# A change to a kernel

A Trainium2 kernel in raw Bass. Each change is traced through the code before it is run; then its result is given, and at the end why.

## The inputs

From the reference program:

~~~python
kernel_name = 'mk_conv_seq_d1_conv_nhwc512_a6ee92'
_drawn_inputs = setup_inputs
def setup_inputs(seed: int = 0):
    np.random.seed(seed)
    _w = jnp.asarray
    def _rec_inputs():
        import jax
        import jax.numpy as jnp
        _gk = jax.random.key(seed)
        x = 7.22e-05 + 1 * jax.random.normal(jax.random.fold_in(_gk, 1), (16, 32, 32, 512), jnp.float32)
        return x
    x = _rec_inputs()
    def _L0_conv_setup():
        import jax, jax.numpy as jnp
        import numpy as np
        N_HEADS = 8
        D_HEAD = 64
        SCALE = D_HEAD ** (-0.5)
        key = jax.random.key(seed)
        k1, k2, k3 = jax.random.split(key, 3)
        B, H, W, C = (16, 32, 32, 512)
        ft = jax.random.normal(k1, (B, H, W, C), dtype=jnp.float32)
        w_qkv = jax.random.normal(k2, (C, N_HEADS * D_HEAD * 3), dtype=jnp.float32) * C ** (-0.5)
        b_qkv = jnp.zeros((N_HEADS * D_HEAD * 3,), dtype=jnp.float32)
        w_out = jax.random.normal(k3, (N_HEADS * D_HEAD, C), dtype=jnp.float32) * (N_HEADS * D_HEAD) ** (-0.5)
        b_out = jnp.zeros((C,), dtype=jnp.float32)
        return {'ft': ft, 'w_qkv': w_qkv, 'b_qkv': b_qkv, 'w_out': w_out, 'b_out': b_out}
    _L0_conv_all = _L0_conv_setup()
    _L0_conv_in = {k: v for k, v in _L0_conv_all.items() if k in ('w_qkv', 'b_qkv', 'w_out', 'b_out', )}
    del _L0_conv_all
    return {
        "x": x,
        "L0_conv_w_qkv": _L0_conv_in["w_qkv"],
        "L0_conv_b_qkv": _L0_conv_in["b_qkv"],
        "L0_conv_w_out": _L0_conv_in["w_out"],
        "L0_conv_b_out": _L0_conv_in["b_out"],
    }
def setup_inputs(seed=0):
    import zlib
    import numpy as np
    out = dict(_drawn_inputs(seed))
    spreads = {'L0_conv_b_qkv': (0.0, 0.1), 'L0_conv_b_out': (0.0, 0.1)}
    factors = {}
    for name, (base, spread) in spreads.items():
        noise = np.random.default_rng([zlib.crc32(name.encode()), seed]).standard_normal(out[name].shape)
        drawn = base * np.exp(spread * noise) if base else spread * noise
        out[name] = jnp.asarray(drawn.astype(out[name].dtype))
    for name, factor in factors.items():
        out[name] = (out[name] * factor).astype(out[name].dtype)
    return out
~~~

## The kernel

This version passes the check below. Parts that the changes do not touch are left out, as marked.

~~~python
import math
from contextlib import ExitStack
import concourse.bass as bass
from concourse import mybir
P = 128
BATCH, HEIGHT, WIDTH, CH = 16, 32, 32, 512
TOKENS = HEIGHT * WIDTH
HEADS, DIM = 8, 64
SCALE = DIM ** -0.5
PROB_BIAS = 8 * math.log(2)
QKV = 3 * DIM
TOKEN_TILES = TOKENS // P
CH_TILES = CH // P
HALF = 512
HALVES = TOKENS // HALF
Q_TILES = HALF // P
UNITS = HEADS * HALVES
UNIT = 4
STEPS = UNITS * UNIT
KEYS_PER_STEP = 2
X_SLOTS, Y_SLOTS, O_SLOTS, HI_SLOTS, LO_SLOTS = 3, 3, 3, 4, 2
W_PARTS, X_PARTS = 4, HALVES * CH_TILES
V_GROUP = HEADS // 2
V_WIDTH = 2 * DIM + 2
PV_W = DIM + 1
SCORE_BANKS, PV_BANK, RING_BANKS, FILL_BANKS = (0, 1, 2), 6, (4, 5), (3, 7)
SCORE_TILES = STEPS * KEYS_PER_STEP
TERMS = 3 * CH_TILES
FIRST_SLOT, LAST_SLOT, BEGIN_SLOT = -17, STEPS + 39, -8
X_SPLIT_SLOT = (-17, -16, -15, -15, -14, -13, -12, -11)
O_TRANSPOSE_SLOT = (62, 64, 65, 67, 68, 69, 70, 72)
PROJECT_PARTS = (((66, 0, TERMS),), ((67, 0, TERMS),), ((68, 0, TERMS),), ((69, 0, TERMS),), ((71, 0, TERMS),),
                 ((74, 0, 6), (76, 6, TERMS)), ((99, 0, 6), (100, 6, TERMS)), ((103, 0, TERMS),))
V_SLOT = ((-13, -12, -11, -9, -6, -5, -4, -3), (11, 15, 18, 20, 23, 26, 28, 31))
Y_BIAS_SLOT = (54, 56, 58, 67, 69, 71, 73, 76)
FIRST_V_SLOT = (-6, -5, -5, -4, -4, -3, -1, 0)
LAST_O_TRANSPOSE_SLOT = (62, 62, 62, 64, 66, 66, 67, 68)
# ... lines 38 to 43 stand in the diff
        return [(begin + half, 0, TERMS)]
    if half == 1:
        return [(begin, 0, 6), (begin + 1, 6, TERMS)]
    if h == 2:
        return [(begin - 2, 0, TERMS)]
    return [(begin - 3, 0, 4), (begin - 2, 4, TERMS)]
MAX_TILES = (((0,), (1,)), ((2,), (3,)), ((4, 5), (6,)), ((7,), ()))
def v_slot(b, group, t):
    return FIRST_V_SLOT[t] if b == 0 and group == 0 else V_SLOT[group][t]
def project_parts(b, t):
    return ((LAST_PROJECT_SLOT[t], 0, TERMS),) if b == BATCH - 1 else PROJECT_PARTS[t]
def fills_of_slot(b, c):
    parts = []
    for h in range(HEADS):
        for half in range(HALVES):
            parts += [(("qk", h, half), first, last) for at, first, last in qk_parts(b, h, half) if at == c]
# ... lines 60 to 65 stand in the diff
def ring_early(c):
    u, at = divmod(c + 5, UNIT)
    return [("row_max", u, n // 2, n % 2) for n in MAX_TILES[at][0]] if 0 <= u < UNITS else []
def ring_late(c):
    u, at = divmod(c + 5, UNIT)
    if not 0 <= u < UNITS:
        return []
    return [("row_max", u, n // 2, n % 2) for n in MAX_TILES[at][1]] + ([("shift", u)] if at == 3 else [])
def transposes_of_slot(b, c):
    slot = LAST_O_TRANSPOSE_SLOT if b == BATCH - 1 else O_TRANSPOSE_SLOT
    return [("o_transpose", t) for t in range(TOKEN_TILES) if slot[t] == c]
def y_biases_of_slot(b, c):
    slot = LAST_Y_BIAS_SLOT if b == BATCH - 1 else Y_BIAS_SLOT
    return [t for t in range(TOKEN_TILES) if slot[t] == c]
def x_splits_of_slot(c):
    return [n for n in range(X_PARTS) if X_SPLIT_SLOT[n] == c]
CANONICAL = range(FIRST_SLOT, LAST_SLOT + 1)
def rank(w):
    kind = w[0]
    if kind == "row_max":
        return (w[1] * Q_TILES + w[2]) * HALVES + w[3]
    if kind == "qk":
        return w[1] * HALVES + w[2]
    if kind == "v":
# ... lines 90 to 96 stand in the diff
        for c in CANONICAL:
            begun += [((STEPS * b + c, phase, b, n), b, w) for phase, work in enumerate(of_slot(b, c)) for n, w in enumerate(work)]
    return [(b, w) for _, b, w in sorted(begun)]
RING_ORDER = in_order(lambda b, c: (ring_early(c), ring_late(c)))
# ... lines 101 to 107 stand in the diff
    for b, (w, first, last, c) in FILL_PIECES:
        if first == 0:
            banks[b, w] = min(FILL_BANKS, key=lambda k: free[k])
        free[banks[b, w]] = STEPS * b + c + (EMPTIED_AFTER[w[0]] if last == TERMS else STEPS)
    return banks
BANK_OF = banks_in_turn()
def before_in_bank():
    found, latest = {}, {}
    for order in (RING_ORDER, FILL_ORDER):
        for work in order:
            bank = BANK_OF[work]
            if bank in latest:
                found[work] = latest[bank]
            latest[bank] = work
# ... lines 122 to 131 left out
SLOTS = [(g, [b for b in range(BATCH) if FIRST_SLOT <= g - STEPS * b <= LAST_SLOT + 2])
         for g in range(BEGIN_SLOT, STEPS * (BATCH - 1) + max(LAST_PROJECT_SLOT) + 3)]
def is_step(g):
    return 0 <= g < STEPS * BATCH
def attention_block(nc: bass.Bass, x, xT, w_qkv, b_qkv, w_out, b_out, out):
# ... lines 137 to 140 left out
    with ExitStack() as ctx:
        def sb(name, shape, dt):
            return ctx.enter_context(nc.sbuf_tensor(name, shape, dt))
        def sem(name):
            return ctx.enter_context(nc.semaphore(name))
        wqkv_hi = sb("wqkv_hi", [P, CH_TILES, HEADS * QKV], f32r)
        wqkv_lo = sb("wqkv_lo", [P, CH_TILES, HEADS * QKV], f32r)
        wout_hi = sb("wout_hi", [P, CH_TILES, CH], f32r)
        wout_lo = sb("wout_lo", [P, CH_TILES, CH], f32r)
        xT_hi = sb("xT_hi", [P, CH_TILES, TOKENS], f32r)
        xT_lo = sb("xT_lo", [P, CH_TILES, TOKENS], f32r)
        oT_hi = sb("oT_hi", [P, O_SLOTS, CH_TILES, P], f32r)
        oT_lo = sb("oT_lo", [P, O_SLOTS, CH_TILES, P], f32r)
        x_in = sb("x_in", [P, X_SLOTS, HALF], f32)
        o_heads = sb("o_heads", [P, TOKEN_TILES, CH], f32)
        v_parts = sb("v_parts", [P, TOKEN_TILES, HEADS, V_WIDTH], f16)
        k_lo_hi = sb("k_lo_hi", [P, 2, TOKENS], f32r)
        k_shift = sb("k_shift", [P, 2, TOKENS], f32r)
        q_hi_hi = sb("q_hi_hi", [P, 2, TOKENS], f32r)
        q_shift = sb("q_shift", [P, 2, TOKENS], f32r)
        p_full = sb("p_full", [P, 2, KEYS_PER_STEP, HALF], f32)
        p_hi = sb("p_hi", [P, HI_SLOTS, KEYS_PER_STEP, HALF], f16)
        p_lo = sb("p_lo", [P, LO_SLOTS, KEYS_PER_STEP, HALF], f16)
# ... lines 164 to 166 left out
        v_bias = sb("v_bias", [P, CH_TILES], f32)
        out_bias = sb("out_bias", [P, CH], f32)
        max_parts = sb("max_parts", [P, 2, Q_TILES, 2], f32)
        row_max = sb("row_max", [P, 2, Q_TILES], f32)
        prob_bias = sb("prob_bias", [P, 1], f32)
        inv_sum = sb("inv_sum", [P, Q_TILES], f32)
        stage = o_heads
        zeros = oT_hi[:, 1, 0, :].bitcast(f32)
        bias_hi, bias_lo = oT_hi[:, 0, :, :], oT_lo[:, 0, :, :]
        psum = ctx.enter_context(nc.psum_tensor("psum", [P, 8, HALF], f32))
        pv = psum[:, PV_BANK, 0:Q_TILES * PV_W].rearrange("p (t e) -> p t e", e=PV_W)
        def bank(b, w):
# ... lines 179 to 194 stand in the diff
        y_biased = sem("y_biased")
        ready = {kind: sem(f"{kind}_ready") for kind in PER_BATCH}
        hi_done = {kind: sem(f"{kind}_hi_done") for kind in ("qk", "v", "o_transpose")}
        q_hi_done = sem("q_hi_done")
        k_lo_done = sem("k_lo_done")
        x_hi_done = sem("x_hi_done")
        x_lo_done = sem("x_lo_done")
        first_x_lo_done = sem("first_x_lo_done")
        done = {kind: sem(f"{kind}_done") for kind in PER_BATCH}
        max_joined = sem("max_joined")
        k_shift_ready = [sem(f"k_shift_ready{k}") for k in range(HALVES)]
        q_hi_hi_ready = [sem(f"q_hi_hi_ready{k}") for k in range(HALVES)]
        scores_ready = sem("scores_ready")
        exp_done = sem("exp_done")
        p_lo_ready = [sem(f"p_lo_ready{k}") for k in range(2)]
        DVE, POOL = False, True
        pv_done = sem("pv_done")
# ... lines 212 to 217 stand in the diff
        def wait(engine, semaphore, n):
            if n > 0:
                engine.wait_ge(semaphore, n)
        def wait_work(engine, signal, b, w):
            wait(engine, signal[w[0]], b * PER_BATCH[w[0]] + rank(w) + 1)
        def wait_low(engine, g):
            wait(engine, p_lo_ready[on_pool(g)], low_parts(g))
        def weight_part(part, c):
            if part < 3:
                return wqkv_hi[:, c, part * HALF:(part + 1) * HALF], wqkv_lo[:, c, part * HALF:(part + 1) * HALF]
            return wout_hi[:, c, :], wout_lo[:, c, :]
        def stage_slot(part, c):
            return (part * CH_TILES + c) % TOKEN_TILES
        def x_part(n):
            half, c = divmod(n, CH_TILES)
            cols = slice(half * HALF, (half + 1) * HALF)
            return xT_hi[:, c, cols], xT_lo[:, c, cols]
        def x_stage(b, n):
            if b == 0:
                return p_full[:, n // 2, n % 2, :] if n < CH_TILES else (y_tile[:, n - CH_TILES, :] if n < CH_TILES + Y_SLOTS
                                                                         else x_in[:, X_SLOTS - 1, :])
            return x_in[:, x_number(b, n) % X_SLOTS, :]
# ... lines 240 to 243 left out
                return y_tile[:, t % LAST_Y_SLOTS, :]
            return y_tile[:, t % Y_SLOTS, :]
        def x_free(engine, b, n):
            if b > 0:
                wait_work(engine, ready, b - 1, ("qk", HEADS - 1, n // CH_TILES))
        def x_number(b, n):
# ... lines 250 to 256 stand in the diff
        @block.sync
# ... lines 258 to 295 stand in the diff
                sp.dma_start(q_hi_hi[DIM:P, h % 2, cols].bitcast(f32),
                             q_hi_hi[0:DIM, h % 2, cols].bitcast(f32)).then_inc(q_hi_hi_ready[half], 16)
                wait_work(sp, hi_done, b, ("qk", h, half))
                sp.dma_start(k_shift[DIM:P, h % 2, cols].bitcast(f32),
                             k_lo_hi[DIM:P, h % 2, cols].bitcast(f32)).then_inc(k_shift_ready[half], 16)
            def y_load(b, t):
                if b == BATCH - 1 and t >= LAST_Y_SLOTS:
                    wait(sp, y_stored[t - LAST_Y_SLOTS], 16 * (b + 1))
                elif b == BATCH - 1 and t >= Y_SLOTS:
                    wait(sp, x_lo_done, (BATCH - 1) * X_PARTS)
                elif t >= Y_SLOTS:
                    wait(sp, y_stored[t - Y_SLOTS], 16 * (b + 1))
                else:
                    wait(sp, y_stored[max(u for u in range(TOKEN_TILES) if u % Y_SLOTS == t)], 16 * b)
                sp.dma_start(y_place(b, t), x_tok[b, t * P:(t + 1) * P, :]).then_inc(y_loaded[t], 16)
            def y_store(b, t):
                wait_work(sp, done, b, ("project", t))
                sp.dma_start(out_tok[b, t * P:(t + 1) * P, :], y_place(b, t)).then_inc(y_stored[t], 16)
            for g, batches in SLOTS:
                for b in batches:
                    c = g - STEPS * b
# ... lines 317 to 322 stand in the diff
                            x_load(*divmod(ahead, X_PARTS))
                    for t in range(TOKEN_TILES):
                        if ("project", t) in completed_in_slot(b, c):
                            y_store(b, t)
                            if t + Y_SLOTS < TOKEN_TILES and b < BATCH - 1:
                                y_load(b, t + Y_SLOTS)
                            if b == BATCH - 1 and t + LAST_Y_SLOTS < TOKEN_TILES:
                                y_load(b, t + LAST_Y_SLOTS)
                        if t < (LAST_Y_SLOTS if b == BATCH - 1 else Y_SLOTS) and t in y_biases_of_slot(b, c + 3):
                            y_load(b, t)
            for t in range(TOKEN_TILES):
                sp.wait_ge(y_stored[t], 16 * BATCH)
        @block.gpsimd
        def _(pool):
            nc.gpsimd.memset(identity[:, :], 0.0).then_inc(consts_ready, 1)
# ... lines 338 to 343 stand in the diff
                nc.gpsimd.tensor_tensor(lo, x_stage(b, n), hi.bitcast(f32),
                                        ALU.subtract).then_inc(x_lo_done, 1)
            def step_lo(g):
                wait(pool, exp_done, KEYS_PER_STEP * (g + 1))
                wait(pool, pv_done, g + 1 - LO_SLOTS)
                nc.gpsimd.tensor_tensor(p_lo[:, g % LO_SLOTS, :, :], p_full[:, g % 2, :, :],
# ... lines 350 to 356 stand in the diff
            for g, batches in SLOTS:
                if is_step(g) and on_pool(g):
                    step_lo(g)
                for b in batches:
                    if b > 0:
                        for n in x_splits_of_slot(g - STEPS * b):
                            x_lo(b, n)
                    for t in y_biases_of_slot(b, g - STEPS * b):
                        y_bias(b, t)
        @block.tensor
# ... lines 367 to 381 stand in the diff
            def three_terms(a_hi, a_lo, b_hi, b_lo):
                return [pair for c in range(CH_TILES) for pair in
                        ((a_hi(c), b_hi(c)), (a_hi(c), b_lo(c)), (a_lo(c), b_hi(c)))]
            def terms_of(w):
                if w[0] == "qk":
                    toks = slice(w[2] * HALF, (w[2] + 1) * HALF)
                    cols = slice(w[1] * QKV, w[1] * QKV + 2 * DIM)
                    return three_terms(lambda c: wqkv_hi[:, c, cols], lambda c: wqkv_lo[:, c, cols],
                                       lambda c: xT_hi[:, c, toks], lambda c: xT_lo[:, c, toks])
                if w[0] == "v":
                    toks = slice(w[2] * P, (w[2] + 1) * P)
                    heads = slice(w[1] * V_GROUP, (w[1] + 1) * V_GROUP)
                    def v_cols(weights):
# ... lines 395 to 400 stand in the diff
            def weights_for(w):
                last_col = {"qk": w[1] * QKV + 2 * DIM, "v": (w[1] + 1) * V_GROUP * QKV}
                return -(-last_col[w[0]] // HALF) if w[0] in last_col else W_PARTS
# ... lines 404 to 421 stand in the diff
            def transpose(b, w):
                claim(b, w)
                t = w[1]
                wait(pe, o_ready, UNITS * b + UNITS - 1 + t // Q_TILES)
                for c in range(CH_TILES):
                    last = nc.tensor.transpose(bank(b, w)[:, c * P:(c + 1) * P], o_heads[:, t, c * P:(c + 1) * P], identity[:, :])
                last.then_inc(ready[w[0]], 1)
            def row_max_tile(b, w):
                _, u, q_tile, k_half = w
                h, half = divmod(u, HALVES)
                claim(b, w)
                wait(pe, k_lo_done, PER_BATCH["qk"] * b + rank(("qk", h, 1)) + 1)
                wait(pe, q_hi_hi_ready[half], (HEADS * b + h + 1) * 16)
                q0 = half * HALF + q_tile * P
                nc.tensor.matmul(bank(b, w), q_hi_hi[:, h % 2, q0:q0 + P],
                                 k_lo_hi[:, h % 2, k_half * HALF:(k_half + 1) * HALF],
                                 start=True, stop=True).then_inc(ready["row_max"], 1)
            def shift_tile(b, w):
                u = w[1]
                claim(b, w)
                wait(pe, max_joined, UNITS * b + u + 1)
                nc.tensor.transpose(bank(b, w)[0:Q_TILES, 0:P], row_max[:, u % 2, :],
                                    identity[:, :]).then_inc(ready["shift"], 1)
            def ring(b, w):
                if w[0] == "row_max":
                    row_max_tile(b, w)
                else:
                    shift_tile(b, w)
            def step_scores(g):
# ... lines 451 to 456 stand in the diff
                        wait_work(pe, done, b, ("qk", h, 1))
                        for k in range(HALVES):
                            wait(pe, k_shift_ready[k], (HEADS * b + h + 1) * 16)
                cols = slice(half * HALF, (half + 1) * HALF)
                for n in range(KEYS_PER_STEP):
                    wait(pe, exp_done, KEYS_PER_STEP * g + n + 1 - len(SCORE_BANKS))
# ... lines 463 to 465 left out
                    nc.tensor.matmul(scores(g, n), k_shift[:, h % 2, keys], q_shift[:, h % 2, cols],
                                     start=False, stop=True).then_inc(scores_ready, 1)
            def step_pv(g):
                b, s = divmod(g, STEPS)
                u = s // UNIT
                h = u // HALVES
                if s % (V_GROUP * HALVES * UNIT) == 0:
                    wait_work(pe, done, b, ("v", h // V_GROUP, TOKEN_TILES - 1))
                if s % UNIT == 0:
                    wait(pe, o_ready, UNITS * b + u)
                wait(pe, exp_done, KEYS_PER_STEP * (g + 1))
                wait_low(pe, g)
                for n in range(KEYS_PER_STEP):
                    kt = key_tile(s, n)
                    for qt in range(Q_TILES):
                        qs = slice(qt * P, (qt + 1) * P)
                        hi, lo = p_hi[:, g % HI_SLOTS, n, qs], p_lo[:, g % LO_SLOTS, n, qs]
                        nc.tensor.matmul(pv[:, qt, :], hi, v_parts[:, kt, h, DIM:DIM + PV_W],
                                         start=kt == 0 and qt == 0, stop=False, skip_group_check=True)
                        nc.tensor.matmul(pv[:, qt, 0:DIM], hi, v_parts[:, kt, h, 0:DIM],
                                         start=False, stop=False, skip_group_check=True)
                        last = nc.tensor.matmul(pv[:, qt, :], lo, v_parts[:, kt, h, DIM:DIM + PV_W],
                                                start=False, stop=kt == TOKEN_TILES - 1, skip_group_check=True)
                last.then_inc(pv_done, 1)
            for g, batches in SLOTS:
# ... lines 491 to 495 left out
                        transpose(b, w)
                for b in batches:
                    for piece in fills_of_slot(b, g - STEPS * b):
                        fill(b, *piece)
                if is_step(g + 1):
                    step_scores(g + 1)
# ... lines 502 to 509 stand in the diff
        def _(act):
            def x_hi(b, n):
# ... lines 512 to 530 stand in the diff
                nc.scalar.copy(oT_hi[:, w[1] % O_SLOTS, :, :],
                               bank(b, w).rearrange("p (c k) -> p c k", c=CH_TILES)).then_inc(hi_done["o_transpose"], 1)
            def qk_hi(b, w):
                _, h, half = w
                cols = slice(half * HALF, (half + 1) * HALF)
                wait_work(act, ready, b, w)
                wait(act, scores_ready, SCORE_TILES * b + 8 * KEYS_PER_STEP * (h - 1))
                nc.scalar.activation(q_hi_hi[0:DIM, h % 2, cols], bank(b, w)[0:DIM, :], ACT.Identity,
                                     bias=qk_bias[0:DIM, h:h + 1]).then_inc(q_hi_done, 1)
                nc.scalar.activation(k_lo_hi[DIM:P, h % 2, cols], bank(b, w)[DIM:P, :], ACT.Identity,
                                     bias=qk_bias[DIM:P, h:h + 1]).then_inc(hi_done["qk"], 1)
            def v_hi(b, w):
                _, group, t = w
                wait_work(act, ready, b, w)
                heads = slice(group * V_GROUP, (group + 1) * V_GROUP)
                nc.scalar.copy(v_parts[:, t, heads, DIM:2 * DIM],
                               bank(b, w)[:, 0:V_GROUP * DIM].rearrange("p (h d) -> p h d", d=DIM)).then_inc(hi_done["v"], 1)
            def exp_tile(g, n):
                if n == 0:
                    wait_low(act, g - 2)
                    wait(act, pv_done, g + 1 - HI_SLOTS)
                wait(act, scores_ready, KEYS_PER_STEP * g + n + 1)
                nc.scalar.activation(p_full[:, g % 2, n, :], scores(g, n), ACT.Exp, scale=SCALE, bias=prob_bias[:, :])
# ... lines 554 to 564 stand in the diff
                    for w in transposes_of_slot(b, g - STEPS * b):
                        transposed_hi(b, w)
                for b in batches:
# ... lines 568 to 573 stand in the diff
                    for w in completed_in_slot(b, g - STEPS * b):
                        if w[0] == "v":
                            v_hi(b, w)
                for b in batches:
# ... lines 578 to 612 stand in the diff
                nc.vector.tensor_tensor(oT_lo[:, slot, :, :], bank(b, w).rearrange("p (c k) -> p c k", c=CH_TILES),
                                        oT_hi[:, slot, :, :].bitcast(f32), ALU.subtract).then_inc(done["o_transpose"], 1)
            def v_lo(b, w):
                _, group, t = w
                wait_work(dve, hi_done, b, w)
                heads = slice(group * V_GROUP, (group + 1) * V_GROUP)
                nc.vector.tensor_tensor(v_parts[:, t, heads, 0:DIM],
                                        bank(b, w)[:, 0:V_GROUP * DIM].rearrange("p (h d) -> p h d", d=DIM),
                                        v_parts[:, t, heads, DIM:2 * DIM], ALU.subtract).then_inc(done["v"], 1)
            def qk_lo(b, w):
                _, h, half = w
                src = bank(b, w)
                wait_work(dve, hi_done, b, w)
                cols = slice(half * HALF, (half + 1) * HALF)
                nc.vector.scalar_tensor_tensor(k_lo_hi[0:DIM, h % 2, cols], src[DIM:P, :], qk_bias[DIM:P, h:h + 1],
                                               k_lo_hi[DIM:P, h % 2, cols].bitcast(f32), ALU.add,
                                               ALU.subtract).then_inc(k_lo_done, 1)
                nc.vector.scalar_tensor_tensor(q_shift[DIM:P, h % 2, cols], src[0:DIM, :], qk_bias[0:DIM, h:h + 1],
                                               q_hi_hi[0:DIM, h % 2, cols].bitcast(f32), ALU.add,
                                               ALU.subtract).then_inc(done["qk"], 1)
            def project_add(b, w):
                t = w[1]
                wait(dve, y_biased, TOKEN_TILES * b + t + 1)
                wait_work(dve, ready, b, w)
                y = y_place(b, t)
                nc.vector.tensor_tensor(y, bank(b, w), y, ALU.add).then_inc(done["project"], 1)
            def row_max_part(b, w):
                _, u, q_tile, k_half = w
                wait_work(dve, ready, b, w)
                nc.vector.reduce_max(max_parts[:, u % 2, q_tile, k_half:k_half + 1], bank(b, w),
                                     AX.X).then_inc(done["row_max"], 1)
                if (q_tile, k_half) == (Q_TILES - 1, 1):
                    wait_work(dve, done, b, w)
                    nc.vector.tensor_reduce(row_max[:, u % 2, :], max_parts[:, u % 2, :, :], AX.X,
                                            ALU.max).then_inc(max_joined, 1)
            def shift_rows(b, w):
                h, half = divmod(w[1], HALVES)
                wait_work(dve, ready, b, w)
                nc.vector.scalar_tensor_tensor(
                    q_shift[0:Q_TILES, h % 2, half * HALF:(half + 1) * HALF].rearrange("r (t q) -> r t q", q=P),
                    bank(b, w)[0:Q_TILES, 0:P].rearrange("r (o q) -> r o q", o=1).broadcast_to([Q_TILES, Q_TILES, P]), -1.0,
                    identity[0:Q_TILES, 0:Q_TILES].rearrange("r (t o) -> r t o", o=1).broadcast_to([Q_TILES, Q_TILES, P]),
                    ALU.mult, ALU.mult).then_inc(done["shift"], 1)
            def step_lo(g):
                wait(dve, exp_done, KEYS_PER_STEP * (g + 1))
                wait(dve, pv_done, g + 1 - LO_SLOTS)
                nc.vector.tensor_tensor(p_lo[:, g % LO_SLOTS, :, :], p_full[:, g % 2, :, :],
                                        p_hi[:, g % HI_SLOTS, :, :], ALU.subtract).then_inc(p_lo_ready[DVE], 1)
            def unit_output(g):
                b, s = divmod(g, STEPS)
                u = s // UNIT
                h, half = divmod(u, HALVES)
                wait(dve, pv_done, g + 1)
                wait(dve, o_ready, UNITS * b + u)
                if h == 0:
                    wait(dve, ready["o_transpose"], TOKEN_TILES * (b - 1) + Q_TILES * (half + 1))
                nc.vector.reciprocal(inv_sum[:, :].rearrange("p (t o) -> p t o", o=1),
                                     pv[:, :, DIM:PV_W]).then_inc(inv_ready, 1)
                wait(dve, inv_ready, UNITS * b + u + 1)
                nc.vector.tensor_tensor(
                    o_heads[:, half * Q_TILES:(half + 1) * Q_TILES, h * DIM:(h + 1) * DIM], pv[:, :, 0:DIM],
# ... lines 674 to 685 stand in the diff
                if is_step(g - 2) and (g - 2) % UNIT == UNIT - 1:
                    unit_output(g - 2)
                for b in batches:
                    for w in transposes_of_slot(b, g - STEPS * b):
                        transposed_lo(b, w)
                for b in batches:
# ... lines 692 to 697 stand in the diff
                    for w in ring_late(g - STEPS * b):
                        if w[0] == "row_max":
# ... lines 700 to 713 stand in the diff
    import concourse.bacc as bacc
    from concourse.bass_utils import run_bass_kernel_spmd
    nc = bacc.Bacc("TRN2", target_bir_lowering=False, num_devices=1)
    arrays, args = {}, []
    for name in _INPUTS:
        a = np.ascontiguousarray(inputs[name])
        arrays[f"in_{name}"] = a
        args.append(nc.dram_tensor(f"in_{name}", a.shape, mybir.dt.from_np(a.dtype), kind="ExternalInput").ap())
    x_T = np.ascontiguousarray(np.asarray(inputs["x"]).reshape(BATCH, TOKENS, CH).transpose(0, 2, 1))
    arrays["in_xT"] = x_T
    args.insert(1, nc.dram_tensor("in_xT", x_T.shape, mybir.dt.from_np(x_T.dtype), kind="ExternalInput").ap())
    result = nc.dram_tensor("result", (BATCH, HEIGHT, WIDTH, CH), mybir.dt.float32, kind="ExternalOutput").ap()
    attention_block(nc, *args, result)
    done = run_bass_kernel_spmd(nc, [arrays], core_ids=[0])
    return done.results[0]["result"]
~~~

## The check

Each version is built for the chip and then run in the instruction-level simulator with its race detector on. The run must end, and the outputs must be finite and agree with the reference within bounds. A version can fail by a data race, a semaphore race, a deadlock, NaN or inf, wrong values, a read of memory that it has not written, or a refusal by the build. The simulator fills memory that was never written with NaN and refuses most reads of bytes that still belong to an earlier tile. The race detector takes semaphore waits and drains, with what follows from them, as order. Queue order serves between TensorE's matmuls and transposes, except in the row-tile case below; on another engine it does not order a compute instruction's write after an earlier compute instruction's read, whatever the distance. It also counts as data races, when nothing orders them, two engines on one PSUM bank and 32-partition quadrant, reads included; two matmuls from different row tiles of one tiling mode into one bank and quadrant; and two Pool instructions in which different Q7 cores both read or both write the same 16 partitions, the cores being counted from each operand's start partition. A wait on an engine's compute instruction covers its earlier compute instructions. Most reads of SBUF or PSUM bytes last written under another tensor's name are refused, padding included.

## Change 1, to the kernel above

~~~diff
--- before.py
+++ after.py
@@ -38,6 +38,7 @@
 LAST_PROJECT_SLOT = (63, 63, 64, 65, 66, 67, 68, 69)
 LAST_Y_BIAS_SLOT = (54, 55, 56, 57, 58, 59, 67, 68)
 LAST_Y_SLOTS = Y_SLOTS + X_SLOTS
+W_OUT_SLOT, BIAS_SLOT = 1, 10
 def qk_parts(b, h, half):
     begin = 8 * (h - 1)
     if h == 0 and b == 0:
@@ -60,6 +61,8 @@
     for group in range(2):
         parts += [(("v", group, t), 0, TERMS) for t in range(TOKEN_TILES) if v_slot(b, group, t) == c]
     parts += [(("project", t), first, last) for t in range(TOKEN_TILES) for at, first, last in project_parts(b, t) if at == c]
+    if b == 0 and c == BIAS_SLOT:
+        parts.append((("bias", 0), 0, TERMS))
     return parts
 def completed_in_slot(b, c):
     return [w for w, _, last in fills_of_slot(b, c) if last == TERMS]
@@ -90,7 +93,7 @@
         return w[1] * TOKEN_TILES + w[2]
     return w[1]
 PER_BATCH = {"row_max": UNITS * Q_TILES * HALVES, "shift": UNITS, "qk": HEADS * HALVES, "v": 2 * TOKEN_TILES,
-             "o_transpose": TOKEN_TILES, "project": TOKEN_TILES}
+             "o_transpose": TOKEN_TILES, "project": TOKEN_TILES, "bias": 1}
 def in_order(of_slot):
     begun = []
     for b in range(BATCH):
@@ -101,7 +104,7 @@
 FILL_PIECES = in_order(lambda b, c: ([(w, 0, TERMS, c) for w in transposes_of_slot(b, c)],
                                      [(w, first, last, c) for w, first, last in fills_of_slot(b, c)]))
 FILL_ORDER = [(b, w) for b, (w, first, _, _) in FILL_PIECES if first == 0]
-EMPTIED_AFTER = {"qk": 1.7, "v": 1.0, "project": 1.1, "o_transpose": 0.8}
+EMPTIED_AFTER = {"qk": 1.7, "v": 1.0, "project": 1.1, "o_transpose": 0.8, "bias": 1.1}
 def banks_in_turn():
     banks = {work: RING_BANKS[n % len(RING_BANKS)] for n, work in enumerate(RING_ORDER)}
     free = dict.fromkeys(FILL_BANKS, -100.0)
@@ -179,16 +182,14 @@
             return psum[:, BANK_OF[b, w], :]
         def scores(g, n):
             return psum[:, score_bank(KEYS_PER_STEP * g + n), :]
-        weights_in = [sem(f"weights_in{k}") for k in range(W_PARTS)]
+        weights_in = [[sem(f"weights_in{k}_{c}") for c in range(CH_TILES)] for k in range(W_PARTS)]
         consts_in = sem("consts_in")
         w_hi_done = sem("w_hi_done")
         w_lo_done = sem("w_lo_done")
-        bias_product = sem("bias_product")
         bias_split = sem("bias_split")
-        bias_ready = sem("bias_ready")
         consts_ready = sem("consts_ready")
         fixed_ready = sem("fixed_ready")
-        first_x_loaded = [sem(f"first_x_loaded{k}") for k in range(HALVES)]
+        first_x_loaded = [sem(f"first_x_loaded{n}") for n in range(X_PARTS)]
         x_loaded = [sem(f"x_loaded{k}") for k in range(X_SLOTS)]
         y_loaded = [sem(f"y_loaded{t}") for t in range(TOKEN_TILES)]
         y_stored = [sem(f"y_stored{t}") for t in range(TOKEN_TILES)]
@@ -212,6 +213,7 @@
         inv_ready = sem("inv_ready")
         o_ready = sem("o_ready")
         zeroed = sem("zeroed")
+        shift_rows_ready = sem("shift_rows_ready")
         block = ctx.enter_context(nc.Block())
         def key_tile(step, n):
             return KEYS_PER_STEP * (step % UNIT) + n
@@ -250,7 +252,7 @@
             return b * X_PARTS + n
         def x_arrived(engine, b, n):
             if b == 0:
-                engine.wait_ge(first_x_loaded[n // CH_TILES], 16 * CH_TILES)
+                engine.wait_ge(first_x_loaded[n], 16)
             else:
                 slot = x_number(b, n) % X_SLOTS
                 engine.wait_ge(x_loaded[slot], 16 * (x_number(b, n) // X_SLOTS + 1 - (X_PARTS + X_SLOTS - 1 - slot) // X_SLOTS))
@@ -258,38 +260,36 @@
         def _(sp):
             w_view = w_qkv.rearrange("(c p) n -> p c n", p=P)
             wo_view = w_out.rearrange("(c p) n -> p c n", p=P)
-            def weight_loads(part):
-                for c in range(CH_TILES):
-                    slot = stage_slot(part, c)
-                    if part >= 2:
-                        sp.wait_ge(w_lo_done, (part - 2) * CH_TILES + c + 1)
-                    src = w_view[:, c, part * HALF:(part + 1) * HALF] if part < 3 else wo_view[:, c, :]
-                    sp.dma_start(stage[:, slot, :], src).then_inc(weights_in[part], 16)
+            def weight_load(part, c):
+                slot = stage_slot(part, c)
+                if part >= 2:
+                    sp.wait_ge(w_lo_done, (part - 2) * CH_TILES + c + 1)
+                src = w_view[:, c, part * HALF:(part + 1) * HALF] if part < 3 else wo_view[:, c, :]
+                sp.dma_start(stage[:, slot, :], src).then_inc(weights_in[part][c], 16)
             def x_load(b, n):
                 half, c = divmod(n, CH_TILES)
                 src = xT[b, c * P:(c + 1) * P, half * HALF:(half + 1) * HALF]
                 if b == 0:
-                    sp.dma_start(x_stage(b, n), src).then_inc(first_x_loaded[half], 16)
+                    sp.dma_start(x_stage(b, n), src).then_inc(first_x_loaded[n], 16)
                 else:
                     sp.wait_ge(first_x_lo_done, X_PARTS)
                     wait(sp, x_lo_done, x_number(b - 1, n) - X_SLOTS + 1)
                     sp.dma_start(x_stage(b, n), src).then_inc(x_loaded[x_number(b, n) % X_SLOTS], 16)
-            weight_loads(0)
-            for n in range(CH_TILES):
-                x_load(0, n)
-            weight_loads(1)
+            for c in range(CH_TILES):
+                weight_load(0, c)
+                x_load(0, c)
             for n in range(CH_TILES, X_PARTS):
                 x_load(0, n)
+            for c in range(CH_TILES):
+                weight_load(1, c)
             with nc.allow_non_contiguous_dma(reason="biases, once"):
                 sp.dma_start(qk_bias[:, :], b_qkv.rearrange("(h e) -> e h", e=QKV)[0:P, :]).then_inc(consts_in, 16)
                 for parity in range(2):
                     sp.dma_start(v_bias[parity * DIM:(parity + 1) * DIM, :],
                                  b_qkv.rearrange("(c h e) -> h e c", h=2, e=QKV)[parity, 2 * DIM:QKV, :]).then_inc(consts_in, 16)
             sp.dma_start(out_bias[:, :], b_out.rearrange("(o n) -> o n", o=1).broadcast_to([P, CH])).then_inc(consts_in, 16)
-            weight_loads(2)
-            weight_loads(3)
-            for n in range(X_SLOTS):
-                x_load(1, n)
+            for c in range(CH_TILES):
+                weight_load(2, c)
             def copy_hi(b, h, half):
                 cols = slice(half * HALF, (half + 1) * HALF)
                 wait(sp, q_hi_done, PER_BATCH["qk"] * b + rank(("qk", h, half)) + 1)
@@ -317,6 +317,11 @@
                     for w in completed_in_slot(b, c):
                         if w[0] == "qk":
                             copy_hi(b, w[1], w[2])
+                        if b == 0 and w == ("qk", 0, 1):
+                            for k in range(CH_TILES):
+                                weight_load(3, k)
+                            for n in range(X_SLOTS):
+                                x_load(1, n)
                     for n in x_splits_of_slot(c):
                         ahead = x_number(b, n) + X_SLOTS
                         if X_PARTS + X_SLOTS <= ahead < BATCH * X_PARTS:
@@ -338,6 +343,10 @@
             pool.wait_ge(consts_ready, 1)
             nc.gpsimd.affine_select(out=identity[:, :], in_=identity[:, :], compare_op=ALU.not_equal, fill=1.0,
                                     base=0, pattern=[[-1, P]], channel_multiplier=1).then_inc(consts_ready, 1)
+            nc.gpsimd.memset(k_shift[0:DIM, :, :].bitcast(f32), 0.0).then_inc(zeroed, 1)
+            nc.gpsimd.memset(q_shift[0:DIM, :, :].bitcast(f32), 0.0)
+            pool.wait_ge(zeroed, 1)
+            nc.gpsimd.memset(k_shift[0:Q_TILES, :, :].bitcast(f32), 1.0).then_inc(shift_rows_ready, 1)
             def x_lo(b, n):
                 wait(pool, x_hi_done, x_number(b, n) + 1)
                 hi, lo = x_part(n)
@@ -350,7 +359,7 @@
                                         p_hi[:, g % HI_SLOTS, :, :], ALU.subtract).then_inc(p_lo_ready[POOL], 1)
             def y_bias(b, t):
                 if b == 0 and t == 0:
-                    pool.wait_ge(bias_ready, 1)
+                    wait_work(pool, done, 0, ("bias", 0))
                 wait(pool, y_loaded[t], 16 * (b + 1))
                 nc.gpsimd.tensor_tensor(y_place(b, t), y_place(b, t), out_bias[:, :],
                                         ALU.add).then_inc(y_biased, 1)
@@ -367,15 +376,6 @@
         def _(pe):
             pe.wait_ge(consts_ready, 2)
             pe.wait_ge(fixed_ready, 1)
-            def bias_through_w_out():
-                pe.wait_ge(bias_split, CH_TILES)
-                for c in range(CH_TILES):
-                    nc.tensor.matmul(psum[:, PV_BANK, :], bias_hi[:, c, :], wout_hi[:, c, :], start=c == 0, stop=False)
-                    nc.tensor.matmul(psum[:, PV_BANK, :], bias_hi[:, c, :], wout_lo[:, c, :], start=False, stop=False)
-                    last = nc.tensor.matmul(psum[:, PV_BANK, :], bias_lo[:, c, :], wout_hi[:, c, :], start=False,
-                                            stop=c == CH_TILES - 1)
-                last.then_inc(bias_product, 1)
-                pe.wait_ge(bias_ready, 1)
             def claim(b, w):
                 if (b, w) in BEFORE_IN_BANK:
                     wait_work(pe, done, *BEFORE_IN_BANK[b, w])
@@ -395,6 +395,9 @@
                         return lambda c: weights[:, c, :].rearrange("p (h e) -> p h e", e=QKV)[:, heads, 2 * DIM:QKV]
                     return three_terms(lambda c: xT_hi[:, c, toks], lambda c: xT_lo[:, c, toks],
                                        v_cols(wqkv_hi), v_cols(wqkv_lo))
+                if w[0] == "bias":
+                    return three_terms(lambda c: bias_hi[:, c, :], lambda c: bias_lo[:, c, :],
+                                       lambda c: wout_hi[:, c, :], lambda c: wout_lo[:, c, :])
                 slot = w[1] % O_SLOTS
                 return three_terms(lambda c: oT_hi[:, slot, c, :], lambda c: oT_lo[:, slot, c, :],
                                    lambda c: wout_hi[:, c, :], lambda c: wout_lo[:, c, :])
@@ -404,18 +407,23 @@
             def fill(b, w, first, last):
                 if first == 0:
                     claim(b, w)
-                    if b == 0:
+                    if b == 0 and w != ("qk", 0, 0):
                         wait(pe, w_lo_done, CH_TILES * weights_for(w))
-                    if w[0] == "project":
+                    if w[0] == "bias":
+                        pe.wait_ge(bias_split, CH_TILES)
+                    elif w[0] == "project":
                         wait_work(pe, done, b, ("o_transpose", w[1]))
                     else:
                         half = w[2] if w[0] == "qk" else w[2] // Q_TILES
-                        if b == 0:
+                        if b == 0 and w != ("qk", 0, 0):
                             wait(pe, first_x_lo_done, CH_TILES * (half + 1))
-                        else:
+                        elif b > 0:
                             wait(pe, x_lo_done, x_number(b - 1, CH_TILES * (half + 1)))
                 width = V_GROUP * DIM if w[0] == "v" else HALF
                 for n, (stationary, moving) in list(enumerate(terms_of(w)))[first:last]:
+                    if b == 0 and w == ("qk", 0, 0) and n % 3 == 0:
+                        wait(pe, w_lo_done, n // 3 + 1)
+                        wait(pe, first_x_lo_done, n // 3 + 1)
                     matmul = nc.tensor.matmul(bank(b, w)[:, 0:width], stationary, moving, start=n == 0, stop=n == TERMS - 1)
                 if last == TERMS:
                     matmul.then_inc(ready[w[0]], 1)
@@ -451,6 +459,8 @@
                 b, s = divmod(g, STEPS)
                 u = s // UNIT
                 h, half = divmod(u, HALVES)
+                if g == 0:
+                    pe.wait_ge(shift_rows_ready, 1)
                 if s % UNIT == 0:
                     wait_work(pe, done, b, ("shift", u))
                     if half == 0:
@@ -502,8 +512,6 @@
                 for b in batches:
                     for w in ring_late(g - STEPS * b):
                         ring(b, w)
-                if g == -1:
-                    bias_through_w_out()
                 if is_step(g - 1):
                     step_pv(g - 1)
         @block.scalar
@@ -512,19 +520,19 @@
                 x_free(act, b, n)
                 x_arrived(act, b, n)
                 nc.scalar.copy(x_part(n)[0], x_stage(b, n)).then_inc(x_hi_done, 1)
-            def weights_hi(part):
-                act.wait_ge(weights_in[part], 16 * CH_TILES)
-                for c in range(CH_TILES):
-                    nc.scalar.copy(weight_part(part, c)[0], stage[:, stage_slot(part, c), :]).then_inc(w_hi_done, 1)
+            def weight_hi(part, c):
+                act.wait_ge(weights_in[part][c], 16)
+                nc.scalar.copy(weight_part(part, c)[0], stage[:, stage_slot(part, c), :]).then_inc(w_hi_done, 1)
             def value_bias_hi():
                 act.wait_ge(consts_in, 64)
                 act.wait_ge(fixed_ready, 1)
                 for c in range(CH_TILES):
                     nc.scalar.activation(bias_hi[:, c, :], zeros, ACT.Identity, bias=v_bias[:, c:c + 1]).then_inc(w_hi_done, 1)
-            weights_hi(0)
-            for n in range(X_PARTS):
+            for c in range(CH_TILES):
+                weight_hi(0, c)
+                x_hi(0, c)
+            for n in range(CH_TILES, X_PARTS):
                 x_hi(0, n)
-            weights_hi(1)
             act.wait_ge(consts_in, 64)
             def transposed_hi(b, w):
                 wait_work(act, ready, b, w)
@@ -554,11 +562,9 @@
                 nc.scalar.activation(p_hi[:, g % HI_SLOTS, n, :], scores(g, n), ACT.Exp,
                                      scale=SCALE, bias=prob_bias[:, :]).then_inc(exp_done, 1)
             for g, batches in SLOTS:
-                if g == BEGIN_SLOT + 3:
-                    weights_hi(2)
                 if g == BEGIN_SLOT + 4:
-                    weights_hi(3)
-                    value_bias_hi()
+                    for c in range(CH_TILES):
+                        weight_hi(2, c)
                 if is_step(g):
                     exp_tile(g, 0)
                 for b in batches:
@@ -568,6 +574,9 @@
                     for w in completed_in_slot(b, g - 1 - STEPS * b):
                         if w[0] == "qk":
                             qk_hi(b, w)
+                        if b == 0 and w == ("qk", 0, 0):
+                            for c in range(CH_TILES):
+                                weight_hi(1, c)
                 if is_step(g):
                     exp_tile(g, 1)
                 for b in batches:
@@ -578,35 +587,37 @@
                     if b > 0:
                         for n in x_splits_of_slot(g - STEPS * b):
                             x_hi(b, n)
+                if g == W_OUT_SLOT:
+                    for c in range(CH_TILES):
+                        weight_hi(3, c)
+                    value_bias_hi()
         @block.vector
         def _(dve):
-            nc.vector.memset(k_shift[0:DIM, :, :].bitcast(f32), 0.0).then_inc(zeroed, 1)
-            nc.vector.memset(q_shift[0:DIM, :, :].bitcast(f32), 0.0)
             nc.vector.memset(v_parts[:, :, :, 2 * DIM:V_WIDTH], 1.0)
             nc.vector.memset(zeros, 0.0)
-            nc.vector.memset(prob_bias[:, :], PROB_BIAS)
-            dve.wait_ge(zeroed, 1)
-            nc.vector.memset(k_shift[0:Q_TILES, :, :].bitcast(f32), 1.0).then_inc(fixed_ready, 1)
-            def weights_lo(part):
-                for c in range(CH_TILES):
-                    dve.wait_ge(w_hi_done, part * CH_TILES + c + 1)
-                    hi, lo = weight_part(part, c)
-                    nc.vector.tensor_tensor(lo, stage[:, stage_slot(part, c), :], hi.bitcast(f32), ALU.subtract).then_inc(w_lo_done, 1)
+            nc.vector.memset(prob_bias[:, :], PROB_BIAS).then_inc(fixed_ready, 1)
+            def weight_lo(part, c):
+                dve.wait_ge(w_hi_done, part * CH_TILES + c + 1)
+                hi, lo = weight_part(part, c)
+                nc.vector.tensor_tensor(lo, stage[:, stage_slot(part, c), :], hi.bitcast(f32), ALU.subtract).then_inc(w_lo_done, 1)
+            def first_x_lo(n):
+                dve.wait_ge(x_hi_done, n + 1)
+                hi, lo = x_part(n)
+                nc.vector.tensor_tensor(lo, x_stage(0, n), hi.bitcast(f32), ALU.subtract).then_inc(first_x_lo_done, 1)
             def value_bias_lo():
                 for c in range(CH_TILES):
                     dve.wait_ge(w_hi_done, (W_PARTS * CH_TILES) + c + 1)
                     nc.vector.tensor_scalar(bias_lo[:, c, :], bias_hi[:, c, :].bitcast(f32), v_bias[:, c:c + 1], -1.0,
                                             ALU.subtract, ALU.mult).then_inc(bias_split, 1)
-            weights_lo(0)
-            for n in range(X_PARTS):
-                dve.wait_ge(x_hi_done, n + 1)
-                hi, lo = x_part(n)
-                nc.vector.tensor_tensor(lo, x_stage(0, n), hi.bitcast(f32), ALU.subtract).then_inc(first_x_lo_done, 1)
-            weights_lo(1)
+            for c in range(CH_TILES):
+                weight_lo(0, c)
+                first_x_lo(c)
+            for n in range(CH_TILES, X_PARTS):
+                first_x_lo(n)
             dve.wait_ge(consts_in, 64)
-            def bias_of_output():
-                dve.wait_ge(bias_product, 1)
-                nc.vector.tensor_tensor(out_bias[:, :], psum[:, PV_BANK, :], out_bias[:, :], ALU.add).then_inc(bias_ready, 1)
+            def bias_of_output(b, w):
+                wait_work(dve, ready, b, w)
+                nc.vector.tensor_tensor(out_bias[:, :], bank(b, w), out_bias[:, :], ALU.add).then_inc(done["bias"], 1)
             def transposed_lo(b, w):
                 wait_work(dve, hi_done, b, w)
                 slot = w[1] % O_SLOTS
@@ -674,12 +685,11 @@
                     inv_sum[:, :].rearrange("p (t o) -> p t o", o=1).broadcast_to([P, Q_TILES, DIM]),
                     ALU.mult).then_inc(o_ready, 1)
             dve.wait_ge(consts_ready, 2)
+            dve.wait_ge(shift_rows_ready, 1)
             for g, batches in SLOTS:
-                if g == BEGIN_SLOT + 3:
-                    weights_lo(2)
                 if g == BEGIN_SLOT + 4:
-                    weights_lo(3)
-                    value_bias_lo()
+                    for c in range(CH_TILES):
+                        weight_lo(2, c)
                 for b in batches:
                     for w in ring_early(g - STEPS * b):
                         row_max_part(b, w)
@@ -692,6 +702,9 @@
                     for w in completed_in_slot(b, g - 1 - STEPS * b):
                         if w[0] == "qk":
                             qk_lo(b, w)
+                        if b == 0 and w == ("qk", 0, 0):
+                            for c in range(CH_TILES):
+                                weight_lo(1, c)
                 if is_step(g) and not on_pool(g):
                     step_lo(g)
                 for b in batches:
@@ -700,14 +713,18 @@
                             row_max_part(b, w)
                         else:
                             shift_rows(b, w)
-                if g == -1:
-                    bias_of_output()
+                if g == W_OUT_SLOT:
+                    for c in range(CH_TILES):
+                        weight_lo(3, c)
+                    value_bias_lo()
                 for b in batches:
                     for w in completed_in_slot(b, g - STEPS * b):
                         if w[0] == "v":
                             v_lo(b, w)
                         elif w[0] == "project":
                             project_add(b, w)
+                        elif w[0] == "bias":
+                            bias_of_output(b, w)
 _INPUTS = ["x", "L0_conv_w_qkv", "L0_conv_b_qkv", "L0_conv_w_out", "L0_conv_b_out"]
 def kernel(**inputs):
     import numpy as np
~~~

### Trace

1. Hunks in order.
- Constants `W_OUT_SLOT, BIAS_SLOT = 1, 10`. `fills_of_slot` appends `("bias", 0)` at b=0, c=10. `PER_BATCH` and `EMPTIED_AFTER` gain "bias", so `ready["bias"]` and `done["bias"]` exist and the fill banks 3 and 7 are reassigned.
- Semaphores: `weights_in` becomes 4x4, `first_x_loaded` becomes 8, `bias_product` and the old `bias_ready` go, `shift_rows_ready` comes.
- SP: loads interleaved; part 3 and `x_load(1, n)` move into the slot loop after `copy_hi` of qk(0,0,1).
- Pool: memsets of `k_shift` and `q_shift` taken over from DVE; `y_bias` waits on `done["bias"]`.
- PE: `bias_through_w_out` (PV bank 6) removed and bias becomes a fill; qk(0,0,0) waits per channel tile; `step_scores(0)` waits `shift_rows_ready`.
- ACT and DVE: split loops interleaved; weight part 1 in slot -7, part 2 in slot -4, part 3 and value bias in slot 1; bias output at slot 10.

2. Semaphore names and numbers. `ready` builds `f"{kind}_ready"`, so the new kind yields "bias_ready"; does it collide? The old `sem("bias_ready")` is deleted in the same change. "shift_rows_ready" differs from "shift_ready". The net growth is 12+6-2+1+2 = 19; the printed list stays well below the 256 that the Trainium skill's overview gives. Closed.

3. Prelude. SP issues weight(0,c) and x(0,c) for c=0..3, then x 4..7, weight part 1, four bias DMAs (`consts_in` 64), then part 2, waiting `w_lo_done >= c+1`. ACT does `weight_hi(0,c)` then `x_hi(0,c)`, each waiting its own semaphore at 16. DVE follows with `w_hi_done >= c+1` and `x_hi_done >= n+1`. No prelude wait needs anything from the slot loop. Each in-flight weight or x load now has its own semaphore, so a partial sum from another DMA cannot meet its wait.

4. Counter order. ACT raises `w_hi_done`: part 0 to 4, part 1 (slot -7) to 8, part 2 (slot -4) to 12, part 3 (slot 1) to 16, value bias to 20. DVE raises `w_lo_done` in the same part order to 16. Thresholds `part * CH_TILES + c + 1` and `W_PARTS * CH_TILES + c + 1` match.

5. qk(0,0,0), slot -8. `three_terms` gives three pairs per c, so n=0,3,6,9 enters c=0,1,2,3. The waits are `w_lo_done` and `first_x_lo_done >= n//3+1` = 1..4. DVE's low waits on ACT's high, so both halves of tile c are covered. Other b=0 work still waits `w_lo_done` for its parts: v group 0 needs column 768, giving 2 parts, 8. Closed by `if b == 0 and w == ("qk", 0, 0) and n % 3 == 0`.

6. Could the moved part 1 deadlock? In slot -7 ACT does `qk_hi(0,0,0)` (needs PE slot -8), then `weight_hi(1,c)` on loads issued in the prelude. DVE does `qk_lo`, then `weight_lo(1,c)`. PE qk(0,0,1) at -7 needs only `w_lo_done` 4 and `first_x_lo_done` 8; v(0,0) at -6 needs 8, reached by DVE in -7. SP at c=-7 waits `q_hi_done` for half 1 (ACT slot -6), then `w_lo_done` 5..8. None of these waits leads back to a later SP instruction. No cycle.

7. Slot -4. ACT starts with `weight_hi(2)`, DVE with `weight_lo(2)`. Part 2 was loaded in the prelude after `w_lo_done` 1..4. ACT's previous work, slot -5, needs PE fills whose claims lie with earlier DVE work. Closed.

8. Slot 1. DVE waits `w_hi_done` 13..20 after its `ring_late`; ACT reaches them after `exp_tile(1,1)`, which needs `scores_ready` 4 from PE slot 0. That PE slot needs `exp_done` 1 for scores(1,1), from ACT slot 0. ACT needs no DVE instruction later than these. Part 3's DMA was issued in SP's -7 slot. No cycle.

9. Staging in `o_heads`. Part 2 uses tiles 0..3, part 3 `(12+c)%8` = 4..7. `unit_output(3)` at slot 5 writes tiles 0..3; `unit_output(7)` at slot 9 writes 4..7. Is a DVE write after DVE reads ordered? Queue order alone would not do. For part 2, DVE's later `done["v"]` increments are waited on by PE before pv, and DVE waits `pv_done`; the reads are covered. For part 3, unit u=1 waits `o_ready` 1, raised in slot 5 after the slot 1 reads. ACT's reads are covered by DVE's `w_hi_done` waits.

10. x stages. `p_full` holds x parts 0..3 until exp at g=0. Exp waits `scores_ready` from PE, which waited `first_x_lo_done` 8. `x_load(1,0)` goes to x_in slot 8%3=2, the place of part 7, and waits `first_x_lo_done` 8. `y_load` first comes at slot 51, behind it on SP. Closed.

11. Pool memsets. All start at partition 0, so each Q7 core keeps its own 16 partitions. Ones over `k_shift[0:4]` follow `pool.wait_ge(zeroed, 1)`. `shift_rows_ready` is raised by the last memset and covers the earlier `q_shift` one. PE waits for it at `if g == 0`, before the first `k_shift`/`q_shift` read; DVE waits before its loop, hence before `shift_rows` overwrites rows 0..3. The DMA copies and `qk_lo` write partitions 64 and up. GpSimd memset into SBUF is legal.

12. `prob_bias`: ACT's own `fixed_ready` wait used to come in slot -4, and now comes only in slot 1, after exp at g=0. Is the exp read unordered? PE waits `fixed_ready` at its start and exp waits `scores_ready` from PE, so the memset is ordered transitively. `fixed_ready` sits on the last DVE memset and so covers `zeros` and the ones in `v_parts`.

13. Bias fill at 10. Slots: qk(2,0) is at 6, free at 7.7; qk(2,1) ends at 9, free at 10.7. Bias takes the bank free at 7.7, whose previous user is done by DVE slot 7. v(1,0) at 11 then takes the 10.7 bank (DVE done in slot 10), and qk(3,0) at 13 the bias bank (free 11.1). A later claim waits `done["bias"] >= 1`, which `bias_of_output` raises in slot 10. PE needs `w_lo_done` 16 and `bias_split` 4, both from slot 1. Width is HALF, one bank, with start at n=0.

14. Operand lifetimes. `bias_hi`, `bias_lo` and `zeros` share oT slots 0 and 1, rewritten from slot 62. Those writes wait `ready["o_transpose"]` from PE, which by then ran the bias matmuls and waited `bias_split`; DVE's and ACT's reads are covered. `out_bias` is read by Pool after `done["bias"]`. Other loops over `completed_in_slot` test the kind, so "bias" passes only into its own branch. The removed PV-bank use leaves pv to begin with its own start=True.

15. Forecast. No step left an open fault. The riskiest new access is ACT's read of `prob_bias` at g=0, closed by `pe.wait_ge(fixed_ready, 1)` with `scores_ready`; next is the Pool memset of the shift rows, closed by `pe.wait_ge(shift_rows_ready, 1)`. Omitted lines (122-131 on bank waits) leave a small remainder. A pass is expected.

Verdict before the run: it passes the check (chance of passing: 88 in 100).

### Result

The version passed the check.

## Why change 1 passed

A near version failed with a data race:

~~~text
RaceCondition: Single-core race (core 0)
WRITE(q_shift) without proper synchronization with prior op WRITE(q_shift) which is Pool instruction #9, but this WRITE is only synchronized with Pool instructions through #7.
Prior Instruction I-1994 :  PL Memset out=[dt.float32@q_shift_set:[[2048, 64], [1, 2048]]] mode=Const constant=0 
[cut]
~~~

From that version to this one:

~~~diff
--- before.py
+++ after.py
@@ -686,4 +686,5 @@
                     ALU.mult).then_inc(o_ready, 1)
             dve.wait_ge(consts_ready, 2)
+            dve.wait_ge(shift_rows_ready, 1)
             for g, batches in SLOTS:
                 if g == BEGIN_SLOT + 4:
~~~

Change 1 moves the zeroing of `q_shift[0:DIM, :, :]` from DVE to Pool, while DVE's `shift_rows` still writes `q_shift[0:Q_TILES, ...]`, inside those partitions. The first such write is unit 0's: `ring_late` yields `("shift", 0)` at c = -2. Two engines now write the same bytes, so a semaphore must order them.

The line that does so is `dve.wait_ge(shift_rows_ready, 1)`, ahead of DVE's slot loop. The increment sits on the ones memset of `k_shift`, which follows the `q_shift` memset on Pool. By the check's rule, a wait on an engine's compute instruction covers its earlier compute instructions.

The near version lacks only that line. Its message names a WRITE of `q_shift` against Pool instruction #9, a Memset of 64 partitions to 0, ordered only through #7. The later write is likely `shift_rows`, and #7 likely the `affine_select` that `dve.wait_ge(consts_ready, 2)` covers. PE's `pe.wait_ge(shift_rows_ready, 1)` could not serve: it stands in `step_scores(0)`, issued in slot -1, after the slot -2 transpose that feeds `shift_rows`.

In the old kernel DVE did the memset itself, and PE's `pe.wait_ge(fixed_ready, 1)` with `ready["shift"]` ordered it before `shift_rows`.

On a chip. No chip run of this version is shown, and a pass in the simulator leaves that open.

The trace in hindsight. The forecast was right. Step 11 decided it: "DVE waits before its loop, hence before `shift_rows` overwrites rows 0..3". Step 15 then names only one of the two waits on `shift_rows_ready`: "closed by `pe.wait_ge(shift_rows_ready, 1)`". That line guards PE's reads; the near run shows that DVE's write needs `dve.wait_ge(shift_rows_ready, 1)`.

Step 11 also says "`qk_lo` write partitions 64 and up". That is true of `q_shift[DIM:P, ...]`, but `qk_lo` also writes `k_lo_hi[0:DIM, ...]`, a buffer that the memsets do not touch.

The sums recount: 19 semaphores more, the bias bank free at 7.7, v(1,0) on the bank free at 10.7. The bank claims in step 13 rest partly on left-out lines; the pass settles that doubt for the checker.

To carry over. When an initial memset moves to another engine, check each engine that later writes those bytes as well as those that read them, and find for each its own wait or chain that is met before its first access; a wait on the reader does not order another engine's earlier write.
